# A change to a kernel

A Trainium2 kernel in raw Bass. Each change is traced through the code before it is run; then its result is given, and at the end why.

## The inputs

From the reference program:

~~~python
kernel_name = 'mk_gnn_preln_d2_gnn_r32_a035f3'
~~~

The reference program's inputs, by name, type and shape:

~~~text
x: float32 [50000, 128]
src: int32 [50000]
dst: int32 [50000]
edge_attr_50: float32 [50000, 50]
edge_weight: float32 [50000]
L1_gnn_We1: float32 [50, 128]
L1_gnn_be1: float32 [128]
L1_gnn_We2: float32 [128, 128]
L1_gnn_be2: float32 [128]
L1_gnn_Wn1: float32 [128, 128]
L1_gnn_bn1: float32 [128]
L1_gnn_Wn2: float32 [128, 128]
L1_gnn_bn2: float32 [128]
~~~

## The kernel

This version passes the check below. Parts that the changes do not touch are left out, as marked.

~~~python
import concourse.bass as bass
from concourse import mybir
from contextlib import ExitStack
ALU = mybir.AluOpType
ACT = mybir.ActivationFunctionType
F32 = mybir.dt.float32
F16 = mybir.dt.float16
BF16 = mybir.dt.bfloat16
I32 = mybir.dt.int32
N = 50000
D = 128
DE = 50
P = 128
Q = 32
T = N // P
TAIL = N - P * T
# ... lines 17 to 29 stand in the diff
MAGIC = float(0x5F3759DF)
NEWTON = 3
# ... lines 32 to 38 stand in the diff
    def link(self, instruction, scalar=False):
        instruction.then_inc(self.sem, 1)
        self.n += 1
        self.eng.wait_ge(self.sem, self.start + self.n)
        if self.waited and scalar:
            self.eng.sem_inc(self.waited, 1)
    def enter(self, i, per_turn, first=0):
        self.before = self.start + self.n - first * per_turn
        self.start, self.n, self.per_turn = i * per_turn + self.before, 0, per_turn
    def leave(self, turns):
        assert self.n == self.per_turn, (self.n, self.per_turn)
        self.start, self.n = self.before + turns * self.per_turn, 0
def build(nc, x, src, dst, src_by_tile, dst_by_tile, attr_t, edge_weight, we1, be1, we2, be2, wn1, bn1, wn2, bn2, out):
    main = P * T
    with ExitStack() as ctx:
        def sb(name, shape, dt=F32):
            return ctx.enter_context(nc.sbuf_tensor(name, shape, dt))
        def sem(name):
            return ctx.enter_context(nc.semaphore(name))
        g_table = nc.dram_tensor("g_table", (N, D), F32).ap()
        z_table = nc.dram_tensor("z_table", (N + UNIT * P, ZW), F32).ap()
        m_table = nc.dram_tensor("m_table", (N + P, D), F32).ap()
        def rows(table):
            return table[0:main, :].rearrange("(p t) d -> p t d", t=T)
        src_i, dst_i = sb("src_i", [P, T + 1], I32), sb("dst_i", [P, T + 1], I32)
        src_f, dst_f = sb("src_f", [P, T + 1]), sb("dst_f", [P, T + 1])
        ew = sb("ew", [P, T + 1])
        d_all, r_all, s_all, dis_all = (sb(n, [P, T + 1]) for n in ("d_all", "r_all", "s_all", "dis_all"))
        eps_d_all = sb("eps_d_all", [P, T + 1])
        ident = sb("ident", [P, P])
        before = sb("before", [P, UNIT * P])
# ... lines 70 to 75 stand in the diff
        b2e_terms = sb("b2e_terms", [3 * Q, 2 * D], BF16)
        first_rows = sb("first_rows", [3 * Q, P], BF16)
        pool_waited = sem("pool_waited")
        steps, pool_steps = Steps(sem("dve_steps")), Steps(sem("pool_steps"), pool_waited)
# ... lines 80 to 105 left out
        def layernorm_coefficients(e, steps, n, k, eps_d, dis, st, small, scale, shift):
            layernorm_scale(e, steps, n, k, eps_d, st, small, scale)
            return layernorm_shift(e, steps, n, k, dis, small, scale, shift)
        ln_steps = 5 + RSQRT_STEPS
        def pairs(tiles):
            return [range(j, min(j + 2, tiles)) for j in range(0, tiles, 2)]
        def size(g):
            if isinstance(g, int) and g >= NG:
                return (1, TAIL) if g == NG else (0, 0)
            return K, P
        def node_groups(eng, group, steps=None, per_group=0):
            with eng.Fori(0, NG // RING) as i:
                if steps:
                    steps.enter(i, RING * per_group)
                for b in range(RING):
                    group(i * RING + b, i, b, K, P)
            if steps:
                steps.leave(NG // RING)
            for b in range(NG % RING + 1):
                group(NG // RING * RING + b, NG // RING, b, *size(NG // RING * RING + b))
        class LayernormNodes:
            def __init__(self, stack, name, table, eps_d, dis, ahead):
                def buf(name_, shape):
                    return stack.enter_context(nc.sbuf_tensor(name_ + name, shape, F32))
                def flag(name_):
                    return stack.enter_context(nc.semaphore(name_ + name))
# ... lines 132 to 138 stand in the diff
                sp.dma_start(self.rows[0:n, b, 0:tiles, :], node_rows(self.table, g, tiles)).then_inc(self.rows_in[b], 16)
            def stats(self, dve, g, i, b, js, n):
# ... lines 141 to 150 left out
            def coefficients(self, e, steps, g, b, slot, many, tiles, n, stage="both"):
                k = tiles * many
                at = slice(b * K, b * K + k)
                eps_d, dis = (a and a[0:n, bass.ds(g * K, k)] for a in (self.eps_d, self.dis))
                scale, shift = self.coef[:, 0, at], self.coef[:, 1, at]
                if stage != "shift":
                    e.wait_ge(self.stats_ready, g + many)
                    layernorm_scale(e, steps, n, k, eps_d, self.st[:, at, :], self.small[:, slot], scale)
# ... lines 159 to 185 stand in the diff
        def node_rows(table, g, tiles):
# ... lines 187 to 194 stand in the diff
        with ExitStack() as ph:
            hot_q = ph.enter_context(nc.sbuf_tensor("hot_q", [P, 3, P, K], BF16))
# ... lines 197 to 203 stand in the diff
            i1 = ph.enter_context(nc.sbuf_tensor("i1", [P, T + 1], I32))
            rest, term = (ph.enter_context(nc.sbuf_tensor(n, [3 * Q, D], F32)) for n in ("rest", "term"))
            r_now = ph.enter_context(nc.sbuf_tensor("r_now1", [P, 3, K], F32))
            deg = ph.enter_context(nc.psum_tensor("deg", [P, 512], F32))
            edges_in, weights_in = ph.enter_context(nc.semaphore("edges_in")), sem("weights_in")
            pads_set, consts_set = ph.enter_context(nc.semaphore("pads_set")), sem("consts_set")
            rows_set = ph.enter_context(nc.semaphore("rows_set"))
            squares = ph.enter_context(nc.sbuf_tensor("squares", [P, ACT_K, T + 1], BF16))
            q_ready, r_ready = (ph.enter_context(nc.semaphore(n)) for n in ("q_ready", "r_ready"))
            squares_ready = ph.enter_context(nc.semaphore("squares_ready"))
            act_hots_ready = ph.enter_context(nc.semaphore("act_hots_ready"))
# ... lines 215 to 221 stand in the diff
                for held, edges in ((src_i, src), (dst_i, dst), (ew, edge_weight)):
                    sp.dma_start(held[:, 0:T], edges[0:main].rearrange("(p t) -> p t", t=T)).then_inc(edges_in, 16)
                    sp.dma_start(held[0:TAIL, T:T + 1], edges[main:N].rearrange("(p t) -> p t", t=1)).then_inc(edges_in, 16)
                for held, w in ((w1e, we1), (w2e, we2), (w1n, wn1), (w2n, wn2)):
                    sp.dma_start(held[:, :], w[:, :]).then_inc(weights_in, 16)
# ... lines 227 to 243 left out
            def _(pool):
                for held in (src_i, dst_i, ew):
                    nc.gpsimd.memset(held[:, T:T + 1], 0).then_inc(pads_set, 1)
                nc.gpsimd.iota(iota_q[:, :, :], [[1, P], [0, K]], base=0, channel_multiplier=0,
                               allow_small_or_imprecise_dtypes=True).then_inc(consts_set, 1)
                nc.gpsimd.iota(iota_r[:, :], [[1, T + 1]], base=0, channel_multiplier=0,
# ... lines 250 to 268 stand in the diff
                    pool_steps.link(nc.gpsimd.tensor_copy(b2e_terms[:, 0:D], rest[:, :]))
                    for at in range(quadrant + 1, 3):
                        later = slice(at * Q, (at + 1) * Q)
                        pool_steps.link(nc.gpsimd.tensor_copy(term[later, :], b2e_terms[later, 0:D]))
# ... lines 273 to 280 stand in the diff
                steps.link(nc.vector.memset(first_rows[:, :], 0.0))
                for at in range(0, 3 * Q, Q):
                    nc.vector.memset(first_rows[at:at + 1, :], 1.0).then_inc(rows_set, 1)
                dve.wait_ge(edges_in, 16 * 6)
# ... lines 285 to 318 left out
                dve.wait_ge(hots_used, NG + 1)
                nc.vector.tensor_scalar(hot_q[0:TAIL, 0, :, 0], iota_q[0:TAIL, :, 0], q[0:TAIL, T:T + 1], None,
# ... lines 321 to 327 stand in the diff
                dve.wait_ge(hots_used, NG + 4)
                nc.vector.tensor_scalar(t1[:, :], deg[:, 0:T + 1], 1.0, None, ALU.min)
# ... lines 330 to 355 left out
            def _(act):
                act.wait_ge(consts_set, CONSTS)
                with act.Fori(0, NG // 3) as i:
                    for b in range(3):
# ... lines 360 to 367 left out
                        nc.scalar.activation(hot_r[:, b, K - ACT_K:K, :], squares[:, :, :], ACT.Relu,
                                             scale=-1.0, bias=1.0).then_inc(act_hots_ready, 1)
                        act.wait_ge(act_hots_ready, g + 1)
        with ExitStack() as ph:
            def buf(name, shape, dt=F32):
                return ph.enter_context(nc.sbuf_tensor(name, shape, dt))
            def flag(name):
                return ph.enter_context(nc.semaphore(name))
            gt, zt = buf("gt", [P, OUT_RING, K, D]), buf("zt", [P, OUT_RING, K, ZW])
            s_now = buf("s_now", [P, OUT_RING, K])
            xt, g_ready = nodes_1.rows, flag("g_ready")
            z_ready = flag("z_ready")
            fill_set = flag("fill_set2")
            block = ph.enter_context(nc.Block())
            @block.sync
            def _(sp):
                def group(g, i, b, tiles, n):
                    sp.wait_ge(z_ready, g + 1)
                    if to := node_group_ahead(g, i, b, RING):
                        nodes_1.load(sp, *to)
                    sp.dma_start(node_rows(g_table, g, tiles), gt[0:n, b % OUT_RING, 0:tiles, :]
                                 ).then_inc(stored[b % OUT_RING], 16)
                    sp.dma_start(node_rows(z_table[0:N, :], g, tiles), zt[0:n, b % OUT_RING, 0:tiles, :]
                                 ).then_inc(stored[b % OUT_RING], 16)
# ... lines 392 to 396 left out
                for b in range(OUT_RING):
                    sp.wait_ge(stored[b], 16 + 32 * len(range(b, NG + 1, OUT_RING)))
            @block.vector
            def _(dve):
# ... lines 401 to 407 stand in the diff
                    for j in range(tiles):
                        last = nc.vector.scalar_tensor_tensor(
                            out=zt[0:n, slot, j, 0:D], in0=xt[0:n, b, j, :], scalar=s_now[0:n, slot, j:j + 1],
                            in1=gt[0:n, slot, j, :], op0=ALU.mult, op1=ALU.add)
                    last.then_inc(z_ready, 1)
# ... lines 413 to 419 stand in the diff
                    slot, cols = b % OUT_RING, bass.ds(g * K, tiles)
                    act.wait_ge(stored[slot], uses(i, b) * 32 + 16)
                    nc.scalar.activation(zt[0:n, slot, 0:tiles, D], d_all[0:n, cols], ACT.Copy)
                    nc.scalar.activation(s_now[0:n, slot, 0:tiles], s_all[0:n, cols], ACT.Copy)
                    act.wait_ge(nodes_1.coef_ready, g + 1)
                    nodes_1.norm(gt, b, slot, range(tiles), n).then_inc(g_ready, 1)
                node_groups(act, group)
        def edge_layer_1():
            with ExitStack() as ph:
                def buf(name, shape, dt=F32):
                    return ph.enter_context(nc.sbuf_tensor(f"{name}_1", shape, dt))
                def bank(name, width):
                    return ph.enter_context(nc.psum_tensor(f"{name}_1", [P, width], F32))
# ... lines 433 to 438 stand in the diff
                same = buf("same", [P, 2, UNITS, BLOCKS * P])
                junk = buf("junk", [P, UNITS, BLOCKS * P], BF16)
                gather_at, sums_at = buf("gather_at", [P, 2, K], I32), buf("sums_at", [P, 2, K], I32)
                key, weight = buf("key", [P, 2, K]), buf("weight", [P, 2, K])
# ... lines 443 to 448 stand in the diff
                compared, summed, sums_ready = flag("compared"), flag("summed"), flag("sums_ready")
                sums_added, added, waited = flag("sums_added"), flag("added"), flag("waited")
                cleared, fill_set = flag("cleared"), flag("fill_set")
# ... lines 452 to 457 stand in the diff
                    for g in range(2 * first):
                        group(g, g // 2, g % 2, K, P)
# ... lines 460 to 466 left out
                    for g in range(2 * last, NG + 1):
                        group(g, g // 2, g % 2, *size(g))
# ... lines 469 to 474 stand in the diff
                            sp.sem_inc(waited, 1)
                            sp.wait_ge(compared, g * UNITS + (k + 1))
                            sp.sem_inc(waited, 1)
                            sp.dma_start(spread[:, b, at:at + many],
                                         src_by_tile[bass.ds(g * (K * P) + at, many)].partition_broadcast(P)
                                         ).then_inc(spread_in[b], 16)
# ... lines 481 to 487 stand in the diff
                    pool.sem_inc(added, 2 * UNITS)
                    pool.dma_start(m_table[N + P // 2:N + P, :], zeros[0:P // 2, 0:D]).then_inc(sums_added, 16)
                    def gather(g, b, k, js, n):
# ... lines 491 to 497 stand in the diff
                    def group(g, i, b, tiles, n):
                        for k, unit in enumerate(units(tiles)):
# ... lines 500 to 507 left out
                            pool.wait_ge(sums_ready, g * UNITS + (k + UNITS + 1))
                            pool.sem_inc(waited, 1)
                            for j in unit:
                                pool.indirect_dma_start(
# ... lines 512 to 518 stand in the diff
                    steps.eng = dve
                    dve.sem_inc(compared, 2 * UNITS)
                    def stage_indices(g, b, tiles, n):
                        nc.vector.tensor_copy(gather_at[0:n, b, 0:tiles],
# ... lines 523 to 529 stand in the diff
                        dve.wait_ge(summed, g * UNITS + (k + 1))
                        dve.wait_ge(compared, g * UNITS + (k + 2 * UNITS))
                        first = k * UNIT * P
# ... lines 533 to 543 left out
                    def pick_rows(g, b, tiles, n):
# ... lines 545 to 549 left out
                        dve.wait_ge(added, g * UNITS + (UNITS + 1))
                        nc.vector.tensor_tensor(sums_at[0:n, b, 0:tiles], mine, way, ALU.add).then_inc(rows_picked, 1)
                    def edges(g, i, b, tiles, n):
                        stage_keys(g, i, b, tiles, n)
# ... lines 554 to 571 stand in the diff
                    for b in range(2):
                        nc.scalar.activation(sums[:, b, :, D:ZW], zeros[:, 0:K * (ZW - D)].rearrange(
                            "p (k d) -> p k d", k=K), ACT.Copy).then_inc(fill_set, 1)
                    act.wait_ge(fill_set, 2)
                    def group(g, i, b, tiles, n):
                        for k, unit in enumerate(units(tiles)):
                            j, head = unit[0], min(len(unit), FIRST // D)
                            act.wait_ge(summed, g * UNITS + (k + 2 * UNITS + 1))
                            act.wait_ge(added, g * UNITS + (k + 2))
                            last = nc.scalar.activation(
                                sums[0:n, b, j:j + head, 0:D],
                                head_p[k][0:n, 0:head * D].rearrange("p (j d) -> p j d", d=D), ACT.Copy)
# ... lines 584 to 596 stand in the diff
                                to = rest_p[k][0:n, :] if m * D == FIRST else head_p[k][0:n, m * D:(m + 1) * D]
                                for later in range(m, len(unit)):
                                    at = block_at(later) + m * P
# ... lines 600 to 606 stand in the diff
                    return ph.enter_context(nc.sbuf_tensor(f"{name}_2", shape, dt))
                def bank(name):
                    return ph.enter_context(nc.psum_tensor(f"{name}_2", [P, 2 * P], F32))
                def flag(name):
                    return ph.enter_context(nc.semaphore(f"{name}_2"))
                got = buf("got", [P, 2, K, ZW])
# ... lines 613 to 669 left out
                def size(g):
                    if isinstance(g, int) and g >= NG:
                        return (1, TAIL) if g == NG else (0, 0)
                    return K, P
# ... lines 674 to 898 left out
                def _(pe):
# ... lines 900 to 947 left out
                    hide(*pair_ahead(0, 0, 0, 0, 1))
                    make_filter(*pair_ahead(0, 0, 0, 0, 0))
# ... lines 950 to 955 stand in the diff
        with ExitStack() as ph:
            def buf(name, shape, dt=F32):
                return ph.enter_context(nc.sbuf_tensor(name, shape, dt))
            def flag(name):
# ... lines 960 to 969 stand in the diff
            branch_summed, branch_added = flag("branch_summed"), flag("branch_added")
            block = ph.enter_context(nc.Block())
            turns = [*range(NG - DEEP, NG), *range(NG - DEEP), NG]
# ... lines 973 to 979 left out
            def deep_groups(eng, group):
# ... lines 981 to 983 left out
                for c in range(NG // DEEP * DEEP, NG + 1):
                    group(c, c // DEEP, c % DEEP, *size(c))
            @block.sync
# ... lines 987 to 1001 stand in the diff
                    if before_ >= 0 and to <= NG:
                        tiles, n = size(to)
                        sp.wait_ge(rows_out[to % DEEP], 16 * (before_ // DEEP + 1))
# ... lines 1005 to 1022 left out
                def group(c, i, b, tiles, n):
                    dve.wait_ge(biased, c + 1)
                    for k, js in enumerate(pairs(tiles)):
                        here = uo[0:n, b, js[0]:js[-1] + 1, :]
                        dve.wait_ge(branch_summed, c * PAIRS + (k + 5))
                        nc.vector.tensor_tensor(here, out_p[(b * PAIRS + k) % 4][0:n, 0:len(js) * D].rearrange(
                            "p (j d) -> p j d", d=D), here, ALU.add).then_inc(branch_added, 1)
                    dve.wait_ge(branch_added, c * PAIRS + (len(pairs(tiles)) + 4))
                    dve.sem_inc(out_ready, 1)
# ... lines 1032 to 1041 left out
                def group(c, i, b, tiles, n):
                    for k in range(len(pairs(tiles))):
                        hide(*pair_ahead(c, i, b, k, 0))
                deep_groups(act, group)
            @block.tensor
            def _(pe):
# ... lines 1048 to 1057 stand in the diff
                    for k, js in enumerate(pairs(tiles)):
                        p, bank_ = c * PAIRS + k, out_p[(b * PAIRS + k) % 4]
# ... lines 1060 to 1082 left out
    inputs["dst_by_tile"] = by_tile(inputs["dst"])
# ... lines 1084 to 1093 left out
~~~

## The check

Each version is built for the chip and then run in the instruction-level simulator with its race detector on. The run must end, and the outputs must be finite and agree with the reference within bounds. A version can fail by a data race, a semaphore race, a deadlock, NaN or inf, wrong values, a read of memory that it has not written, or a refusal by the build. The simulator fills memory that was never written with NaN and refuses most reads of bytes that still belong to an earlier tile.

## Change 1, to the kernel above

~~~diff
--- before.py
+++ after.py
@@ -17,13 +17,19 @@
 K = 10
 NG = T // K
 PAIRS = K // 2
-RING = 16
-OUT_RING = 8
+RING = 12
+OUT_RING = 4
+SUMS_RING = 8
+BATCH = 4
 ACT_K = 2
 PACE = 1
 UNIT = 5
 UNITS = K // UNIT
-AHEAD = {1: 4}
+AHEAD = 7
+X_AT = (4, 8, 9)
+XT = len(X_AT)
+X_TILES = (NG - 1) * XT
+X_EARLY, X_LATE, X_BATCH = 40, 6, 6
 DEEP = 16
 ZW = 132
 EPS = 1e-5
@@ -32,7 +38,7 @@
 RSQRT_STEPS = 1 + 4 * NEWTON
 assert NG * K == T and NG % 3 == 0 and NG % 2 == 1 and PAIRS > 2 and UNITS * UNIT == K and UNITS == 2
 assert RING % OUT_RING == 0 and OUT_RING % 2 == 0 and NG % 2 == 1 and 2 < NG % RING < RING
-assert max(AHEAD.values()) <= RING - 2 and DEEP % RING == 0 and DEEP < NG
+assert AHEAD <= RING - 2 and RING % BATCH == 0 and DEEP % SUMS_RING == 0 and DEEP < NG
 class Steps:
     def __init__(self, sem, waited=None):
         self.eng, self.sem, self.start, self.n, self.waited = None, sem, 0, 0, waited
@@ -70,6 +76,8 @@
         spare_row = sb("spare_row", [P, 1])
         spare_rows = sb("spare_rows", [P, K])
         zeros = sb("zeros", [P, K * D])
+        iota_r = sb("iota_r", [P, T + 1], F16)
+        first_node, end_node, tail_node = (sb(n, [P, 1]) for n in ("first_node", "end_node", "tail_node"))
         w1e, w2e, w1n, w2n = sb("w1e", [DE, D]), sb("w2e", [D, D]), sb("w1n", [D, D]), sb("w2n", [D, D])
         b1e, b1n = sb("b1e", [D, 1]), sb("b1n", [D, 1])
         b2e, b2n = sb("b2e", [3 * Q, D]), sb("b2n", [P, D])
@@ -132,7 +140,7 @@
                 self.table, self.eps_d, self.dis, self.ahead = table, eps_d, dis, ahead
                 self.rows = buf("rows", [P, RING, K, table.shape[1]])
                 self.st, self.coef = buf("st", [P, RING * K, 6]), buf("coef", [P, 2, RING * K])
-                self.small = buf("small", [P, RING // 2 + 1, 4, 2 * K])
+                self.small = buf("small", [P, RING // BATCH, 4, BATCH * K])
                 self.rows_in = [flag(f"rows_in{b}") for b in range(RING)]
                 self.stats_ready, self.coef_ready = flag("stats_ready"), flag("coef_ready")
             def load(self, sp, g, i, b, tiles, n):
@@ -159,27 +167,15 @@
                 if stage != "scale":
                     layernorm_shift(e, steps, n, k, dis, self.small[:, slot], scale, shift
                                     ).then_inc(self.coef_ready, many)
-            def pool_program(self, pool, stage, then=None, then_steps=0):
+            def pool_program(self, pool):
                 pool_steps.eng = pool
-                def pair_of_groups(g, i, b, stage):
-                    if stage:
-                        self.coefficients(nc.gpsimd, pool_steps, g, b, b // 2, 2, K, P, stage)
-                    if then:
-                        then(g, i, b, 2)
-                for b in range(0, RING, 2):
-                    pair_of_groups(b, 0, b, stage if b < self.ahead else "both")
-                with pool.Fori(1, NG // RING) as i:
-                    pool_steps.enter(i, RING // 2 * (ln_steps + then_steps), first=1)
-                    for b in range(0, RING, 2):
-                        pair_of_groups(i * RING + b, i, b, "both")
-                pool_steps.leave(NG // RING)
-                i, b = NG // RING, NG % RING - 1
-                for at in range(0, b, 2):
-                    pair_of_groups(i * RING + at, i, at, "both")
-                self.coefficients(nc.gpsimd, pool_steps, NG - 1, b, RING // 2 - 1, 1, K, P)
-                if then:
-                    then(NG - 1, i, b, 1)
-                self.coefficients(nc.gpsimd, pool_steps, NG, b + 1, RING // 2, 1, 1, TAIL)
+                for g in range(0, NG, BATCH):
+                    many, b = min(BATCH, NG - g), g % RING
+                    self.coefficients(nc.gpsimd, pool_steps, g, b, b // BATCH, many, K, P, "both" if g else "shift")
+                    fetch_x_rows(pool, X_EARLY + X_LATE + g // BATCH * X_BATCH, X_BATCH)
+                self.coefficients(nc.gpsimd, pool_steps, NG, NG % RING, RING // BATCH - 1, 1, 1, TAIL)
+                rounds = (NG + BATCH - 1) // BATCH
+                fetch_x_rows(pool, X_EARLY + X_LATE + rounds * X_BATCH, X_TILES)
         def node_group_ahead(g, i, b, m):
             to = g + m, i + (b + m) // RING, (b + m) % RING, *size(g + m)
             return to if to[3] else None
@@ -187,8 +183,19 @@
             if tiles == 1:
                 return table[main:N, :].rearrange("(t p) d -> p t d", t=1)
             return rows(table)[:, bass.ds(g * K, K), :]
+        x_rows_stack = ctx.enter_context(ExitStack())
+        x_rows = x_rows_stack.enter_context(nc.sbuf_tensor("x_rows", [P, X_TILES, D], F32))
+        x_rows_in = sem("x_rows_in")
+        def x_tile(h, m):
+            return (h - 1) * XT + m
+        def fetch_x_rows(pool, at, many):
+            for which in range(at, min(at + many, X_TILES)):
+                col = (1 + which // XT) * K + X_AT[which % XT]
+                pool.indirect_dma_start(x_rows[:, which, :], None, x[:, :],
+                                        bass.IndirectOffsetOnAxis(dst_i[:, col:col + 1], axis=0)
+                                        ).then_inc(x_rows_in, 16)
         nodes_1_stack = ctx.enter_context(ExitStack())
-        nodes_1 = LayernormNodes(nodes_1_stack, "_n1", x, None, dis_all, AHEAD[1])
+        nodes_1 = LayernormNodes(nodes_1_stack, "_n1", x, None, dis_all, AHEAD)
         stored = [sem(f"stored{b}") for b in range(OUT_RING)]
         def uses(i, b):
             return i * (RING // OUT_RING) + b // OUT_RING
@@ -197,7 +204,6 @@
             hot_r = ph.enter_context(nc.sbuf_tensor("hot_r", [P, 3, K, T + 1], BF16))
             iota_q = ph.enter_context(nc.sbuf_tensor("iota_q", [P, P, K], F16))
             q_short = ph.enter_context(nc.sbuf_tensor("q_short", [P, T + 1], F16))
-            iota_r = ph.enter_context(nc.sbuf_tensor("iota_r", [P, T + 1], F16))
             q = ph.enter_context(nc.sbuf_tensor("q", [P, T + 1], F32))
             r = ph.enter_context(nc.sbuf_tensor("r", [P, T + 1], F32))
             t1 = ph.enter_context(nc.sbuf_tensor("t1", [P, T + 1], F32))
@@ -215,7 +221,7 @@
             hots_ready = ph.enter_context(nc.semaphore("hots_ready"))
             hots_used = ph.enter_context(nc.semaphore("hots_used"))
             block = ph.enter_context(nc.Block())
-            PADS, CONSTS = 3, 9
+            PADS, CONSTS = 3, 12
             @block.sync
             def _(sp):
                 sp.wait_ge(pads_set, PADS)
@@ -250,19 +256,24 @@
                                allow_small_or_imprecise_dtypes=True).then_inc(consts_set, 1)
                 nc.gpsimd.iota(spare_row[:, :], [[0, 1]], base=N, channel_multiplier=1,
                                allow_small_or_imprecise_dtypes=True).then_inc(consts_set, 1)
+                for node, base, step in ((first_node, 0, T), (end_node, T, T), (tail_node, main, 1)):
+                    nc.gpsimd.iota(node[:, :], [[0, 1]], base=base, channel_multiplier=step,
+                                   allow_small_or_imprecise_dtypes=True).then_inc(consts_set, 1)
                 for at in range(0, K, UNIT):
                     nc.gpsimd.iota(spare_rows[:, at:at + UNIT], [[P, UNIT]], base=N, channel_multiplier=1,
                                    allow_small_or_imprecise_dtypes=True).then_inc(consts_set, 1)
                 nc.gpsimd.memset(zeros[:, :], 0.0).then_inc(consts_set, 1)
                 nc.gpsimd.memset(before[:, :], 1.0).then_inc(consts_set, 1)
                 nc.gpsimd.memset(ident[:, :], 0.0).then_inc(consts_set, 1)
-                pool.wait_ge(consts_set, 8)
+                pool.wait_ge(consts_set, 11)
                 nc.gpsimd.affine_select(out=ident[:, :], in_=ident[:, :], compare_op=ALU.not_equal, fill=1.0, base=0,
                                         pattern=[[-1, P]], channel_multiplier=1).then_inc(consts_set, 1)
                 last = before[:, (UNIT - 1) * P:UNIT * P]
                 nc.gpsimd.affine_select(out=last, in_=last, compare_op=ALU.is_ge, fill=0.0, base=0, pattern=[[-1, P]],
                                         channel_multiplier=1).then_inc(consts_set, 1)
                 pool_steps.eng = pool
+                pool.wait_ge(edges_in, 16 * 6)
+                fetch_x_rows(pool, 0, X_EARLY)
                 pool.wait_ge(weights_in, 16 * 8)
                 pool_steps.link(nc.gpsimd.tensor_copy(rest[:, :], b2e[:, :]))
                 for quadrant in range(3):
@@ -273,8 +284,8 @@
                         pool_steps.link(nc.gpsimd.tensor_tensor(rest[later, :], rest[later, :], term[later, :],
                                                                 ALU.subtract))
                 pool_steps.link(nc.gpsimd.tensor_copy(b2e_terms[:, D:2 * D], b2e_terms[:, 0:D]))
-                for b in range(0, AHEAD[1], 2):
-                    nodes_1.coefficients(nc.gpsimd, pool_steps, b, b, b // 2, 2, K, P, "scale")
+                nodes_1.coefficients(nc.gpsimd, pool_steps, 0, 0, 0, BATCH, K, P, "scale")
+                fetch_x_rows(pool, X_EARLY, X_LATE)
             @block.vector
             def _(dve):
                 steps.eng = dve
@@ -321,7 +332,7 @@
                                         ALU.is_equal)
                 nc.vector.tensor_scalar(hot_r[0:TAIL, 0, 0, :], iota_r[0:TAIL, :], r[0:TAIL, T:T + 1], None,
                                         ALU.is_equal).then_inc(hots_ready, 1)
-                for b in range(AHEAD[1]):
+                for b in range(AHEAD):
                     nodes_1.stats(dve, b, 0, b, range(K), P).then_inc(nodes_1.stats_ready, 1)
                 steps.link(nc.vector.tensor_tensor(t1[:, :], src_f[:, :], dst_f[:, :], ALU.not_equal))
                 steps.link(nc.vector.tensor_tensor(ew[:, :], ew[:, :], t1[:, :], ALU.mult))
@@ -401,7 +412,7 @@
                 for b in range(OUT_RING):
                     nc.vector.memset(zt[:, b, :, D + 1:ZW], 0.0).then_inc(fill_set, 1)
                 def group(g, i, b, tiles, n):
-                    if to := node_group_ahead(g, i, b, AHEAD[1]):
+                    if to := node_group_ahead(g, i, b, AHEAD):
                         nodes_1.stats(dve, *to[:3], range(to[3]), to[4]).then_inc(nodes_1.stats_ready, 1)
                     slot = b % OUT_RING
                     dve.wait_ge(g_ready, g + 1)
@@ -413,7 +424,7 @@
                 node_groups(dve, group)
             @block.gpsimd
             def _(pool):
-                nodes_1.pool_program(pool, "shift")
+                nodes_1.pool_program(pool)
             @block.scalar
             def _(act):
                 def group(g, i, b, tiles, n):
@@ -433,6 +444,7 @@
                 def flag(name):
                     return ph.enter_context(nc.semaphore(f"{name}_1"))
                 FIRST = 4 * D
+                COUNT = [sum(j not in X_AT for j in range(k * UNIT, (k + 1) * UNIT)) for k in range(UNITS)]
                 BLOCKS = UNIT * (UNIT + 1) // 2
                 got, sums = buf("got", [P, 2, K, D]), buf("sums", [P, 2, K, ZW])
                 spread = buf("spread", [P, 2, K * P], I32)
@@ -443,6 +455,17 @@
                 dup, detour = buf("dup", [P, K]), buf("detour", [P, K])
                 head_p = [bank(f"head_p{k}", FIRST) for k in range(UNITS)]
                 rest_p = [bank(f"rest_p{k}", D) for k in range(UNITS)]
+                x_spread = buf("x_spread", [P, 2, XT * P], I32)
+                x_hot, x_main = buf("x_hot", [P, XT * P]), buf("x_main", [P, XT * P])
+                x_r, x_dis, x_dis_terms = buf("x_r", [P, NG, XT]), buf("x_dis", [P, 2, XT]), buf("x_dis_terms", [P, XT, T + 1], BF16)
+                x_st, x_small = buf("x_st", [P, XT, 6]), buf("x_small", [P, 4, XT])
+                x_scale, x_shift = buf("x_scale", [P, 2, XT]), buf("x_shift", [P, 2, XT])
+                x_r_term, x_r_int = buf("x_r_term", [P, NG, XT]), buf("x_r_int", [P, NG, XT], I32)
+                x_r_far = buf("x_r_far", [P, NG, XT])
+                dis_p = [bank(f"dis_p{m}", 4 * D) for m in range(XT)]
+                x_spread_in = [flag(f"x_spread_in{b}") for b in range(2)]
+                x_hot_ready, x_looked_up, x_dis_ready = flag("x_hot_ready"), flag("x_looked_up"), flag("x_dis_ready")
+                x_coef_ready, x_normed = flag("x_coef_ready"), flag("x_normed")
                 indices_staged, rows_picked = flag("indices_staged"), flag("rows_picked")
                 spread_in = [flag(f"spread_in{b}") for b in range(2)]
                 gathered = [[flag(f"gathered{b}_{k}") for k in range(UNITS)] for b in range(2)]
@@ -452,6 +475,15 @@
                 block = ph.enter_context(nc.Block())
                 def units(tiles):
                     return [range(j, min(j + UNIT, tiles)) for j in range(0, tiles, UNIT)]
+                def fetched(h, unit):
+                    return [j for j in unit if isinstance(h, int) and not 0 < h < NG or j not in X_AT]
+                def arrived(g, i, b, k):
+                    if isinstance(g, int) and g >= NG:
+                        return i * (16 * COUNT[k]) + 16
+                    extra = 0 if b else 16 * (UNIT - COUNT[k])
+                    return i * (16 * COUNT[k]) + (16 * COUNT[k] + extra)
+                def with_x(h):
+                    return not isinstance(h, int) or 0 < h < NG
                 def block_at(m):
                     return m * (m + 1) // 2 * P
                 def groups(eng, group, per_turn=None, first=0, last=NG // 2 - 1):
@@ -469,6 +501,13 @@
                 @block.sync
                 def _(sp):
                     def group(g, i, b, tiles, n):
+                        if with_x(g):
+                            sp.wait_ge(x_hot_ready, g)
+                            sp.sem_inc(waited, 1)
+                            for m, j in enumerate(X_AT):
+                                sp.dma_start(x_spread[:, b, m * P:(m + 1) * P],
+                                             dst_by_tile[bass.ds(g * (K * P) + j * P, P)].partition_broadcast(P)
+                                             ).then_inc(x_spread_in[b], 16)
                         for k, unit in enumerate(units(tiles)):
                             at, many = k * UNIT * P, len(unit) * n
                             sp.wait_ge(added, g * UNITS + (k + 1))
@@ -481,7 +520,8 @@
                             if tiles == K:
                                 sp.dma_start(rows(m_table)[:, bass.ds(g * K + k * UNIT, UNIT), :],
                                              zeros[:, 0:UNIT * D].rearrange("p (k d) -> p k d", d=D)).then_inc(cleared, 16)
-                    groups(sp, group)
+                    sp.sem_inc(x_hot_ready, 2)
+                    groups(sp, group, first=1)
                     sp.wait_ge(cleared, 16 * NG * UNITS)
                 @block.gpsimd
                 def _(pool):
@@ -491,7 +531,7 @@
                         if k == 0:
                             pool.wait_ge(indices_staged, g + 1)
                             pool.sem_inc(waited, 1)
-                        for j in js:
+                        for j in fetched(g, js):
                             pool.indirect_dma_start(got[0:n, b, j, :], None, g_table[:, :],
                                                     bass.IndirectOffsetOnAxis(gather_at[0:n, b, j:j + 1], axis=0)
                                                     ).then_inc(gathered[b][k], 16)
@@ -512,7 +552,7 @@
                                     z_table[:, :], bass.IndirectOffsetOnAxis(sums_at[0:n, b, j:j + 1], axis=0),
                                     sums[0:n, b, j, :], None, compute_op=ALU.add).then_inc(sums_added, 16)
                     gather(0, 0, 0, units(K)[0], P)
-                    groups(pool, group)
+                    groups(pool, group, first=1)
                     pool.wait_ge(sums_added, 16 * (T + 2))
                 @block.vector
                 def _(dve):
@@ -523,7 +563,13 @@
                                               dst_i[0:n, bass.ds(g * K, tiles)]).then_inc(indices_staged, 1)
                     def stage_keys(g, i, b, tiles, n):
                         cols = bass.ds(g * K, tiles)
-                        nc.vector.tensor_copy(weight[0:n, b, 0:tiles], ew[0:n, cols])
+                        last = nc.vector.tensor_copy(weight[0:n, b, 0:tiles], ew[0:n, cols])
+                        if with_x(g):
+                            steps.link(last)
+                            steps.link(nc.vector.tensor_tensor(weight[:, b, X_AT[0]:X_AT[0] + 1],
+                                                               weight[:, b, X_AT[0]:X_AT[0] + 1], x_dis[:, b, 0:1], ALU.mult))
+                            steps.link(nc.vector.tensor_tensor(weight[:, b, X_AT[1]:X_AT[2] + 1],
+                                                               weight[:, b, X_AT[1]:X_AT[2] + 1], x_dis[:, b, 1:3], ALU.mult))
                         steps.link(nc.vector.tensor_copy(key[0:n, b, 0:tiles], src_f[0:n, cols]))
                         dve.wait_ge(spread_in[b], i * (16 * UNITS) + 16 * len(units(tiles)))
                     def compare(g, b, k, unit, n):
@@ -554,18 +600,63 @@
                         for k, unit in enumerate(units(tiles)):
                             compare(g, b, k, unit, n)
                         pick_rows(g, b, tiles, n)
+                    def x_positions():
+                        nodes = dst_f[:, 0:main // P].rearrange("p (g k) -> p g k", k=K)
+                        nc.vector.tensor_copy(x_r[:, :, 0:1], nodes[:, :, X_AT[0]:X_AT[0] + 1])
+                        steps.link(nc.vector.tensor_copy(x_r[:, :, 1:3], nodes[:, :, X_AT[1]:X_AT[2] + 1]))
+                        r, t, whole, far = x_r[:, :, :], x_r_term[:, :, :], x_r_int[:, :, :], x_r_far[:, :, :]
+                        nc.vector.tensor_scalar(far, r, float(main), None, ALU.is_ge)
+                        steps.link(nc.vector.tensor_scalar(whole, r, 1.0 / T, None, ALU.mult))
+                        steps.link(nc.vector.tensor_copy(t, whole))
+                        steps.link(nc.vector.scalar_tensor_tensor(out=r, in0=t, scalar=-float(T), in1=r,
+                                                                  op0=ALU.mult, op1=ALU.add))
+                        for op, bound, step in ((ALU.is_lt, 0.0, float(T)), (ALU.is_ge, float(T), -float(T))):
+                            steps.link(nc.vector.tensor_scalar(t, r, bound, step, op, ALU.mult))
+                            steps.link(nc.vector.tensor_tensor(r, r, t, ALU.add))
+                        steps.link(nc.vector.scalar_tensor_tensor(out=t, in0=r, scalar=-float(T), in1=far,
+                                                                  op0=ALU.add, op1=ALU.mult))
+                        steps.link(nc.vector.tensor_tensor(r, r, t, ALU.subtract))
+                    def x_edges(h, i, b):
+                        dve.wait_ge(x_spread_in[b], i * (16 * XT) + (16 * XT if b else 0))
+                        nodes = x_spread[:, b, :]
+                        steps.link(nc.vector.tensor_scalar(x_main[:, :], nodes, first_node[:, :], None, ALU.is_ge))
+                        steps.link(nc.vector.scalar_tensor_tensor(out=x_main[:, :], in0=nodes, scalar=end_node[:, :],
+                                                                  in1=x_main[:, :], op0=ALU.is_lt, op1=ALU.mult))
+                        nc.vector.scalar_tensor_tensor(out=x_hot[:, :], in0=nodes, scalar=tail_node[:, :],
+                                                       in1=x_main[:, :], op0=ALU.is_equal, op1=ALU.add
+                                                       ).then_inc(x_hot_ready, 1)
+                        for m in range(XT):
+                            last = nc.vector.bn_stats(x_st[:, m, :], x_rows[:, bass.ds(x_tile(h, m), 1), :].rearrange(
+                                "p o d -> p (o d)"))
+                        steps.link(last)
+                        dve.wait_ge(x_normed, h)
+                        layernorm_coefficients(nc.vector, steps, P, XT, None, None, x_st, x_small,
+                                               x_scale[:, b, :], x_shift[:, b, :]).then_inc(x_coef_ready, 1)
+                        dve.wait_ge(x_looked_up, h)
+                        for m in range(XT):
+                            last = nc.vector.scalar_tensor_tensor(
+                                out=x_dis_terms[:, m, :], in0=iota_r[:, :], scalar=x_r[:, bass.ds(h, 1), m],
+                                in1=dis_p[m][:, 0:T + 1], op0=ALU.is_equal, op1=ALU.mult,
+                                accum_out=x_dis[:, b, m:m + 1])
+                        steps.link(last)
+                        dve.sem_inc(x_dis_ready, 1)
                     def group(g, i, b, tiles, n):
                         if size(g + 2)[0]:
                             for k in range(UNITS):
-                                dve.wait_ge(gathered[b][k], i * (16 * UNIT) + 16 * UNIT)
+                                dve.wait_ge(gathered[b][k], arrived(g, i, b, k))
                             stage_indices(g + 2, b, *size(g + 2))
                         if size(g + 1)[0]:
                             dve.wait_ge(rows_picked, g + 1)
                             edges(g + 1, i + b, 1 - b, *size(g + 1))
+                        if with_x(g + 2):
+                            x_edges(g + 2, i + 1, b)
                     for g in range(2):
                         stage_indices(g, g, K, P)
+                    x_positions()
                     edges(0, 0, 0, K, P)
-                    groups(dve, group, 2 * 3)
+                    dve.wait_ge(x_rows_in, 16 * X_TILES)
+                    x_edges(1, 0, 1)
+                    groups(dve, group, 2 * (6 + 4 + (ln_steps - 1)))
                 @block.scalar
                 def _(act):
                     act.sem_inc(sums_ready, UNITS)
@@ -584,13 +675,26 @@
                             if len(unit) > head:
                                 last = nc.scalar.activation(sums[0:n, b, j + head, 0:D], rest_p[k][0:n, :], ACT.Copy)
                             last.then_inc(sums_ready, 1)
+                        if with_x(g + 2):
+                            x_norm(g + 2, b)
+                    def x_norm(h, b):
+                        act.wait_ge(x_coef_ready, h)
+                        for m, j in enumerate(X_AT):
+                            last = nc.scalar.activation(
+                                got[:, b, j, :], x_rows[:, bass.ds(x_tile(h, m), 1), :].rearrange("p o d -> p (o d)"),
+                                ACT.Relu, scale=x_scale[:, b, m:m + 1], bias=x_shift[:, b, m:m + 1])
+                        last.then_inc(x_normed, 1)
+                    act.sem_inc(x_normed, 2)
+                    x_norm(1, 1)
                     groups(act, group)
                 @block.tensor
                 def _(pe):
                     pe.sem_inc(summed, 2 * UNITS)
                     def group(g, i, b, tiles, n):
                         for k, unit in enumerate(units(tiles)):
-                            pe.wait_ge(gathered[b][k], i * (16 * UNIT) + 16 * len(unit))
+                            pe.wait_ge(gathered[b][k], arrived(g, i, b, k))
+                            if with_x(g):
+                                pe.wait_ge(x_normed, g + 2)
                             pe.wait_ge(compared, g * UNITS + (k + 2 * UNITS + 1))
                             pe.wait_ge(sums_ready, g * UNITS + (k + 1))
                             for m in range(len(unit)):
@@ -600,7 +704,18 @@
                                     last = nc.tensor.matmul(to, same[0:n, b, k, at:at + n], got[0:n, b, unit[later], :],
                                                             start=(later == m), stop=(later == len(unit) - 1))
                             last.then_inc(summed, 1)
-                    groups(pe, group)
+                        if with_x(g + 2):
+                            look_up(g + 2)
+                    def look_up(h):
+                        pe.wait_ge(x_hot_ready, h + 2)
+                        pe.wait_ge(x_dis_ready, h)
+                        for m in range(XT):
+                            last = nc.tensor.matmul(dis_p[m][:, 0:T + 1], x_hot[:, m * P:(m + 1) * P], dis_all[:, :],
+                                                    start=True, stop=True)
+                        last.then_inc(x_looked_up, 1)
+                    pe.sem_inc(x_dis_ready, 1)
+                    look_up(1)
+                    groups(pe, group, first=1)
         def edge_layer_2():
             with ExitStack() as ph:
                 def buf(name, shape, dt=F32):
@@ -950,6 +1065,7 @@
                     groups(pe, group)
         nodes_1_stack.close()
         edge_layer_1()
+        x_rows_stack.close()
         uo = sb("uo", [P, DEEP, K, D])
         u_in = [sem(f"u_in{slot}") for slot in range(DEEP)]
         edge_layer_2()
@@ -960,10 +1076,10 @@
                 return ph.enter_context(nc.semaphore(name))
             def banks(name):
                 return [ph.enter_context(nc.psum_tensor(f"{name}{b}", [P, 2 * P], F32)) for b in range(4)]
-            mn = buf("mn", [P, OUT_RING, K, D])
+            mn = buf("mn", [P, SUMS_RING, K, D])
             hidden = buf("hidden5", [P, 4, 2 * P])
             mt_p, out_p = banks("mt_p"), banks("out_p")
-            sums_in = [flag(f"sums_in{b}") for b in range(OUT_RING)]
+            sums_in = [flag(f"sums_in{b}") for b in range(SUMS_RING)]
             rows_out = [flag(f"rows_out{slot}") for slot in range(DEEP)]
             biased, out_ready = flag("biased"), flag("out_ready")
             turned, hid_ready = flag("turned"), flag("hid5_ready")
@@ -987,15 +1103,15 @@
             def _(sp):
                 def load(c):
                     tiles, n = size(c)
-                    sp.dma_start(mn[0:n, c % OUT_RING, 0:tiles, :], node_rows(m_table[0:N, :], turns[c], tiles)
-                                 ).then_inc(sums_in[c % OUT_RING], 16)
-                for c in range(OUT_RING):
+                    sp.dma_start(mn[0:n, c % SUMS_RING, 0:tiles, :], node_rows(m_table[0:N, :], turns[c], tiles)
+                                 ).then_inc(sums_in[c % SUMS_RING], 16)
+                for c in range(SUMS_RING):
                     load(c)
                 for c in range(NG + 1):
                     tiles, n = size(c)
                     sp.wait_ge(out_ready, c + 1)
-                    if c + OUT_RING <= NG:
-                        load(c + OUT_RING)
+                    if c + SUMS_RING <= NG:
+                        load(c + SUMS_RING)
                     sp.dma_start(node_rows(out, turns[c], tiles), uo[0:n, c % DEEP, 0:tiles, :]
                                  ).then_inc(rows_out[c % DEEP], 16)
                     before_, to = c - 2, c - 2 + DEEP
@@ -1048,10 +1164,10 @@
                 pe.sem_inc(branch_summed, 4)
                 def turn(p, i, b, k, js, n):
                     if k == 0:
-                        pe.wait_ge(sums_in[b % OUT_RING], i * (16 * DEEP // OUT_RING) + 16 * (b // OUT_RING + 1))
+                        pe.wait_ge(sums_in[b % SUMS_RING], i * (16 * DEEP // SUMS_RING) + 16 * (b // SUMS_RING + 1))
                     pe.wait_ge(hid_ready, p + 1)
                     for m, j in enumerate(js):
-                        last = nc.tensor.transpose(mt_p[(b * PAIRS + k) % 4][:, m * n:(m + 1) * n], mn[0:n, b % OUT_RING, j, :],
+                        last = nc.tensor.transpose(mt_p[(b * PAIRS + k) % 4][:, m * n:(m + 1) * n], mn[0:n, b % SUMS_RING, j, :],
                                                    ident[0:n, 0:n])
                     last.then_inc(turned, 1)
                 def group(c, i, b, tiles, n):
~~~

### Trace

1. The diff, hunk by hunk.
 - Constants: RING 16→12, OUT_RING 8→4, new SUMS_RING 8 and BATCH 4, `AHEAD = 7` (was 4), X_AT (4,8,9), X_TILES = 38·3 = 114.
 - The assert becomes `AHEAD <= RING - 2 and RING % BATCH == 0 ...`.
 - `iota_r` moves to the outer scope. `first_node`, `end_node`, `tail_node` are added.
 - `small` becomes [P,3,4,40]. `pool_program` becomes a static loop over batches of four.
 - `x_rows` [P,114,D], `x_rows_in` and `fetch_x_rows` (indirect DMA) are added.
 - CONSTS goes 9→12. Pool waits `edges_in` and fetches early rows.
 - DVE primes `range(AHEAD)` stats, and `group` looks AHEAD.
 - Edge layer 1 gains x_spread, x_hot, x_main, x_r, x_dis, the dis_p banks, and the semaphores x_hot_ready, x_looked_up, x_dis_ready, x_coef_ready, x_normed. Gather counts become COUNT, and new steps run on SP, DVE, ACT and PE.
 - The last phase uses SUMS_RING for mn and sums_in.

2. Constants. N=50000 gives T=390, TAIL=80, NG=39. 39 % 12 = 3, and 2<3<12 holds; 12 % 4 = 0; 16 % 8 = 0; 7 ≤ 10. Every printed assert passes.

3. Space of the large buffers. rows shrinks from 81920 to 61440 bytes per partition. x_rows adds 114·512 = 58368. gt and zt shrink from 83200 to 41600. The node phase therefore falls slightly, by about 3.7 KB before small parts. The histogram phase grows by about 38 KB before small parts, and its total is not formed here.

4. Fetch ranges. Early covers 0..39, late 40..45, ten batches of six cover 46..105, and the last call covers 106..113. The column is (1+which//3)·10+X_AT, so groups 1..38 are all filled. `pool.wait_ge(edges_in, 16 * 6)` precedes the first read of dst_i, and DVE waits for all 16·114 before its first read of x_rows.

5. Constant count. Three more iotas make 11 before the two affine_selects, which matches `pool.wait_ge(consts_set, 11)` with 2·UNIT-step iotas included, as 8 did before. Total 12+... checks against 9+3.
 Correction: the old wait of 8 stood against CONSTS 9 and the new 11 against 12, so each rises by the three added; the second affine_select does make old 10 by a naive count, but the iotas in the omitted lines decide that total and it is not guessed at.

6. Pool batches. g = 0,4,..,36; `many` is 4 and finally 3; b = g % 12 is 0,4,8,0,... The tail uses b=3, coefficient column 30, next to columns 0..29 of batch 36. Is a coefficient slot overwritten early? Stats of g need rows loaded after z_ready of g−12, and z_ready follows g_ready, hence ACT's norm. The shift of batch 0 finds its scale done in the earlier phase.

7. DVE node loop. `node_groups` is printed and unchanged: `with eng.Fori(0, NG // RING) as i` and inside `group(i * RING + b, i, b, K, P)`. Now NG//RING = 3, so the loop covers g = 0..35; the static end covers 36..39. Inside, `if to := node_group_ahead(g, i, b, AHEAD)` calls `size(g + m)`. In the loop g is a register expression, not an int, so size returns `K, P` and `to[3]` is always true. Nothing there can drop a group past the end.

8. First trip: i=0, b=0 gives to=(7,0,7). Middle trip: i=1, b=5 gives g=17, to=(24,2,0). Both exist. Last turn, i=2: b=8 gives g=32, to=(39,3,3), the tail group handled as ten tiles of 128 rows. b=9 gives g=33, to=(40,3,4). b=10 and 11 give groups 41 and 42. Groups 40, 41, 42 do not exist.

9. Was this so before? With RING 16 and AHEAD 4 the loop ended at g=31 and reached at most 35, under NG; the static groups 32..39 then used the int test. The bound needed is NG//RING·RING + AHEAD ≤ NG: 32+4=36 then, 36+7=43 now. The changed assert does not state it.

10. What does `stats(40, 3, 4)` wait for? The body of stats is left out, but it receives i and b, and `load` signals `rows_in[b]` by 16 per use. Slot 4 holds groups 4, 16, 28: three loads, value 48. A read for turn 3 needs the fourth load, 64. Could SP load group 40? SP's loop lines are left out; SP looks RING ahead, which in the earlier code would have passed the end from a full dynamic loop (31+16=47), so it must stop at real groups. A load of 40 would also slice columns 400..409 of a 390-column view. The count of 64 therefore has no producer.

11. Consequence. DVE stops at g=33 before its wait for g_ready 34 and before z_ready 34. SP waits for z_ready 34 and the block never ends. This happens on every schedule.

12. Remaining places: edge layer 1. `arrived`: even slots start with a full group 0 (5 per unit), then COUNT 4 or 3; i=1, b=0, k=0 gives 16·(4+4+1) = 144 = 16·(5+4). Group 39 gives 19·16·COUNT+16. These counts match `fetched`.

13. x handshakes. SP adds 2 to x_hot_ready, x_edges(h) brings it to h+2, and look_up waits h+2. x_dis_ready is 1 plus finished x_edges, so look_up(h) follows the read of h−1. x_normed starts at 2; PE for group 1 waits 3, met by x_norm(1). x_norm(h) overwrites got only after ACT's wait on summed of h−2.

14. Values. x_positions yields v mod 390 with both corrections, and 390 for v ≥ 49920. x_hot selects the partition holding v, and the sum picks dis_all there. One PSUM input per DVE instruction, as the Trainium skill's PSUM page requires.

15. Last phase. Slot c % 8 is used twice per 16 groups, and PE waits i·32 + 16·(b//8+1), which matches one load of 16 per use.

16. Weighing. The edge-layer additions close. The look-ahead of 7 overruns the last dynamic turn, where only three static groups plus the tail remain (36..39). The forecast is that DVE waits for a row load that SP never issues, so the run hangs in the first node phase. The unseen wait inside stats is the one supposition.

Verdict before the run: it deadlocks (chance of passing: 14 in 100).

### Result

The version failed with a data race.

~~~text
RaceCondition: Serialization hazard (Pool instruction with Q7 core 2 reading SBUF partitions 32-47 then Pool instruction with Q7 core 0 reading SBUF partitions 32-47): the earlier instruction completes at semaphore $103 >= 640 and engine Pool has only waited for $103 >= 0 when the current instruction issues; two Q7 cores both reading, or both writing, the same 16 SBUF partitions at the same time can corrupt data and hang the Pool engine (seen on trn2 hardware). Make the Pool engine wait for the earlier instruction's completion before it issues the current one.
Earlier instruction:
I-226 :  PL DMACopy out=[dt.float32@x_rows_set+4992:[[14592, 128], [1, 128]]] in=[dt.float32@in_x_set:[[128, 50000], [1, 128]], dt.int32@dst_i_set+144:[[391, 128], [1, 1]], R[Pool_last_index_224]] queue=qPoolDynamic mode=Copy oob_is_err=True cce_op=AluOpType.bypass single_packet=False ant_dge_precooked=False  update:S[x_rows_in]+=16
Current instruction:
I-232 :  PL TensorCopy wait:S[pool_steps]>=2 out=[dt.float32@term_set+4096:[[128, 32], [1, 128]]] in=[dt.bfloat16@b2e_terms_set+8192:[[256, 32], [1, 128]]]  update:S[pool_steps]++1
~~~

## Trying a fix

The earlier instruction is the fortieth gather of `fetch_x_rows(pool, 0, X_EARLY)`: offset 4992 is 39·128, and 640 is 16·40. Its `dst_i` read gives partitions 32-47 to Q7 core 2. The current one copies `b2e_terms[later, 0:D]` to `term[later, :]`; 8192/256 starts it at partition 32, so core 0 reads those partitions. Pool waits only `edges_in`, `weights_in` and `pool_steps` between them. The added fetch before the quadrant loop set this off. Pool must wait for all forty gathers; one wait after the call covers every shifted copy. The printed coefficient calls start at partition 0, where the cores agree. The patch also mends the overrun of steps 7 to 9: DVE's last dynamic turn asks for groups past 39, so that turn becomes static.

~~~diff
--- before.py
+++ after.py
@@ -275,4 +275,5 @@
                 pool.wait_ge(edges_in, 16 * 6)
                 fetch_x_rows(pool, 0, X_EARLY)
+                pool.wait_ge(x_rows_in, 16 * X_EARLY)
                 pool.wait_ge(weights_in, 16 * 8)
                 pool_steps.link(nc.gpsimd.tensor_copy(rest[:, :], b2e[:, :]))
@@ -422,5 +423,9 @@
                             in1=gt[0:n, slot, j, :], op0=ALU.mult, op1=ALU.add)
                     last.then_inc(z_ready, 1)
-                node_groups(dve, group)
+                with dve.Fori(0, NG // RING - 1) as i:
+                    for b in range(RING):
+                        group(i * RING + b, i, b, K, P)
+                for g in range((NG // RING - 1) * RING, NG + 1):
+                    group(g, g // RING, g % RING, *size(g))
             @block.gpsimd
             def _(pool):
~~~

The wait for 640 orders all early gathers before the shifted copies, and later fetches are issued after it, so its count is exact. DVE's dynamic turns now end at group 23 and reach 30; groups 24 to 39 use integers, for which `size` stops the look-ahead at the tail. No space changes. The risk is another fault in the large edge-layer addition, or in left-out lines, which the early stop hid. Chance of passing: 66 in 100.

The patched version passed the check.

The pass confirms that the wait for 640 clears the race; it was not run on a chip. It cures it, giving up overlap between the early gathers and the copies at partition 0. `edges_in` does not stand "between them": its wait precedes the gathers. No run tested DVE's static turn alone, so neither a hang nor its mending is proven. The assert on `AHEAD` still states no such bound; with DVE's last dynamic turn made static, the bound is (NG // RING - 1) * RING + AHEAD <= NG, here 24 + 7 against 39.

## Why change 1 failed

The deciding rule, that two Q7 cores must not read the same 16 partitions without a completion wait, is the message's. Before the change no gathers stood ahead of the quadrant loop, so its copies had no such pair.

The hazard is real on trn2. Whether this pair would harm is unclear: the linked copies before I-232 ran core 2 past its I-226 share if that core works in order, as the Trainium skill's GPSIMD page describes; not run.

The trace in hindsight. Step 4 closed too early. It checked the fetches against `edges_in` and against DVE's read of `x_rows`, and did not look at the Pool instructions printed just below `fetch_x_rows(pool, 0, X_EARLY)`.

Step 5's correction is right that each count rises by three, but wrong to leave the total open: Pool's constants are all printed. Five iotas and three memsets make 8, two selects make 10; now 11 and 13, against CONSTS 9 and 12.

Steps 7 to 11 named a fault that the failing run does not show, since the race is in an earlier block. The overrun to groups 40..42 does follow from the printed `size` and the bound 36+7; the hang itself rests on the unseen `stats` body and was not run alone. The patched version lacks the overrun: `with dve.Fori(0, NG // RING - 1) as i` ends the dynamic turns at 23, reaching 30.

To carry over. When indirect DMAs are added to the Pool queue ahead of Pool compute, look for a wait for the DMAs' completion before any compute instruction in which a different Q7 core reads the same 16 partitions that a core read for the DMAs, or writes the same 16 that a core wrote. The cores are counted from each operand's start partition, so overlapping operands with different starts are the ones to check.
